# A change to a kernel

A Trainium2 kernel in raw Bass. Each change is traced through the code before it is run; then its result is given, and at the end why.

## The inputs

From the reference program:

~~~python
kernel_name = 'mk_prb_d1_jaxref_r8_fab4a4'
_drawn_inputs = setup_inputs
def setup_inputs(seed: int=0):
    np.random.seed(seed)
    _w = jnp.asarray
    def _L0_attn_setup():
        import jax, jax.numpy as jnp
        import numpy as np
        EPS = 1e-08
        GROUPS = 128
        def log_g(x):
            return jnp.where(x >= 0, jnp.log(jax.nn.relu(x) + 0.5 + EPS), -jax.nn.softplus(-x) + EPS)
        def grouped_linear(x, W):
            B, S, D = x.shape
            G = W.shape[0]
            xg = x.reshape(B, S, G, D // G)
            y = jnp.einsum('bsgi,goi->bsgo', xg, W)
            return y.reshape(B, S, -1)
        def parallel_scan_log(log_coeffs, log_values):
            a_star = jnp.cumsum(log_coeffs + EPS, axis=1)
            log_h0_plus_b_star = jax.lax.cumlogsumexp(log_values - a_star, axis=1)
            return jnp.exp(a_star + log_h0_plus_b_star)
        key = jax.random.key(seed)
        k_x, k_f, k_i, k_h = jax.random.split(key, 4)
        B, S, D, H = (4, 1024, 128, 128)
        din_g, dout_g = (D // GROUPS, H // GROUPS)
        fan_in = din_g
        bound = 1.0 / np.sqrt(fan_in)
        x_t = jax.random.normal(k_x, (B, S, D), dtype=jnp.float32)
        Wf = jax.random.uniform(k_f, (GROUPS, dout_g, din_g), jnp.float32, -bound, bound)
        Wi = jax.random.uniform(k_i, (GROUPS, dout_g, din_g), jnp.float32, -bound, bound)
        Wh = jax.random.uniform(k_h, (GROUPS, dout_g, din_g), jnp.float32, -bound, bound)
        return {'x_t': x_t, 'Wf': Wf, 'Wi': Wi, 'Wh': Wh}
    _L0_attn_in = _L0_attn_setup()
    def _L0_ffn_setup():
        import jax, jax.numpy as jnp
        import numpy as np
        TOP_K = 2
        key = jax.random.key(seed)
        ks = jax.random.split(key, 5)
        B, T, D, F, E = (4, 256, 128, 512, 8)
        s = 0.02
        return {'x': jax.random.normal(ks[0], (B, T, D), jnp.float32), 'gate_w': jax.random.normal(ks[1], (D, E), jnp.float32) * s, 'w1': jax.random.normal(ks[2], (E, D, F), jnp.float32) * s, 'w3': jax.random.normal(ks[3], (E, D, F), jnp.float32) * s, 'w2': jax.random.normal(ks[4], (E, F, D), jnp.float32) * s}
    _L0_ffn_in = _L0_ffn_setup()
    _d = {'L0_attn_x_t': _L0_attn_in['x_t'], 'L0_attn_Wf': _L0_attn_in['Wf'], 'L0_attn_Wi': _L0_attn_in['Wi'], 'L0_attn_Wh': _L0_attn_in['Wh'], 'L0_ffn_gate_w': _L0_ffn_in['gate_w'], 'L0_ffn_w1': _L0_ffn_in['w1'], 'L0_ffn_w3': _L0_ffn_in['w3'], 'L0_ffn_w2': _L0_ffn_in['w2']}
    _x0 = _d['L0_attn_x_t']
    _d['L0_attn_x_t'] = jax.random.normal(jax.random.fold_in(jax.random.key(seed), 1), (8, 256, 128), dtype=_x0.dtype)
    del _x0
    return _d
def setup_inputs(seed=0):
    import zlib
    import numpy as np
    out = dict(_drawn_inputs(seed))
    spreads = {}
    factors = {'L0_ffn_gate_w': 8.0,
     'L0_ffn_w1': 8.0,
     'L0_ffn_w3': 8.0,
     'L0_ffn_w2': 8.0,
     'L0_attn_Wf': 6.197,
     'L0_attn_Wi': 5.353}
    for name, (base, spread) in spreads.items():
        noise = np.random.default_rng([zlib.crc32(name.encode()), seed]).standard_normal(out[name].shape)
        drawn = base * np.exp(spread * noise) if base else spread * noise
        out[name] = jnp.asarray(drawn.astype(out[name].dtype))
    for name, factor in factors.items():
        out[name] = (out[name] * factor).astype(out[name].dtype)
    return out
~~~

## The kernel

This version passes the check below. Parts that the changes do not touch are left out, as marked.

~~~python
from contextlib import ExitStack
import concourse.bass as bass
from concourse import mybir
ALU = mybir.AluOpType
ACT = mybir.ActivationFunctionType
AX = mybir.AxisListType
F32 = mybir.dt.float32
F16 = mybir.dt.float16
BF16 = mybir.dt.bfloat16
I32 = mybir.dt.int32
F32R = mybir.dt.float32r
P = 128
TOP_K = 2
LN_EPS = 1e-5
EPS = 1e-8
# ... lines 16 to 21 stand in the diff
    B, S, D = x.shape
    E, _, F = w1.shape
    T = B * S
    NT = T // P
    FC = F // P
# ... lines 27 to 36 stand in the diff
            return ctx.enter_context(nc.sbuf_tensor(name, shape, dt))
# ... lines 38 to 47 stand in the diff
        ident = sb("ident", [P, P])
        before = sb("before", [P, P], BF16)
        ones = sb("ones", [P, P], BF16)
        expert_worth = sb("expert_worth", [P, E])
        block_edge = sb("block_edge", [P, NT])
        block_no = sb("block_no", [P, NB])
        slot_no = sb("slot_no", [P, P], F16)
        token_no1 = sb("token_no1", [P, NT])
# ... lines 56 to 62 stand in the diff
        root = sb("root", [P, NT])
        newton = sb("newton", [P, NT])
        rstd = sb("rstd", [P, NT])
        logits = sb("logits", [P, TOP_K, NT, E])
        hits = sb("hits", [P, NT, E])
        worth = sb("worth", [P, NT, E])
        best_worth = sb("best_worth", [P, NT])
        is_choice = sb("is_choice", [P, TOP_K, NT, E])
# ... lines 71 to 77 stand in the diff
        count = sb("count", [P, E])
        over_edge = sb("over_edge", [P, E, NT])
# ... lines 80 to 85 left out
        slot = sb("slot", [P, NSET])
        slot_i = sb("slot_i", [P, NSET], I32)
# ... lines 88 to 96 stand in the diff
        index = sb("index", [P, NB, 2], I32)
        passed = sb("passed", [1, NB, E])
# ... lines 99 to 123 stand in the diff
        consts_zero = sem("consts_zero")
        consts_ready = sem("consts_ready")
        minus_ready = sem("minus_ready")
        stats_ready = sem("stats_ready")
        moments_ready = sem("moments_ready")
        var_ready = sem("var_ready")
# ... lines 130 to 135 stand in the diff
        logits_ready = sem("logits_ready")
        routing_step = sem("routing_step")
        chosen_ready = sem("chosen_ready")
        counts_ready = sem("counts_ready")
        slot_ready = sem("slot_ready")
# ... lines 141 to 146 stand in the diff
        index_ready = sem("index_ready")
        expert_ready = sem("expert_ready")
        hi_ready = sem("hi_ready")
        lo_ready = sem("lo_ready")
        capped = sem("capped")
        exp_ready = sem("exp_ready")
        ln_ready = sem("ln_ready")
        hid_ready = sem("hid_ready")
        softplus_ready = sem("softplus_ready")
        diff_ready = sem("diff_ready")
        update_ready = sem("update_ready")
# ... lines 158 to 161 left out
        gathered = [sem(f"gathered{j}") for j in range(LOOP)]
        xgT_ps_ready = sem("xgT_ps_ready")
        xg_hi_ready = sem("xg_hi_ready")
        xg_lo_ready = sem("xg_lo_ready")
        gate_done = sem("gate_done")
        up_done = sem("up_done")
        silu_ready = sem("silu_ready")
        hb_ready = sem("hb_ready")
# ... lines 170 to 172 left out
        y_ps_ready = sem("y_ps_ready")
        yb_ready = sem("yb_ready")
        scattered = [sem(f"scattered{j}") for j in range(LOOP)]
        y_back = [sem(f"y_back{q}") for q in range(4)]
        first_added = sem("first_added")
        out_ready = sem("out_ready")
        out_stored = sem("out_stored")
# ... lines 180 to 185 stand in the diff
            return c if g is None else g * LOOP + c
        def need(eng, what, g, c):
            if g is not None:
                eng.wait_ge(what, g * LOOP + (c + 1))
            elif c >= 0:
                eng.wait_ge(what, c + 1)
        def landed(eng, what, g, c):
            turns = c // LOOP + 1
            if g is not None:
                eng.wait_ge(what[c % LOOP], g * 16 + 16 * turns)
            elif c >= 0:
                eng.wait_ge(what[c % LOOP], 16 * turns)
        def run_blocks(eng, body, lead):
            for b in range(lead):
                body(None, b)
            with eng.Fori(0, B) as g:
                for c in range(lead, lead + LOOP):
                    body(g, c)
            for b in range(lead + B * LOOP, NB):
                body(None, b)
        @block.sync
        def _(sp):
            for q in range(4):
                sp.dma_start(xs[:, q * QT:(q + 1) * QT, :], x_rows[:, q * QT:(q + 1) * QT, :]).then_inc(x_in[q], 16)
            sp.dma_start(gate_sb[:, :], gate_w).then_inc(cols_in, 16)
            for n, src in enumerate((Wf, Wi, Wh)):
# ... lines 212 to 218 stand in the diff
                else:
# ... lines 220 to 225 stand in the diff
            for q in range(4):
                for k in range(TOP_K):
                    rows = slice(k * T + q * QT * P, k * T + (q + 1) * QT * P)
                    sp.dma_start(y_back_at[k][:, q * QT:(q + 1) * QT, :],
                                 y_rows[rows, :].rearrange("(t p) d -> p t d", p=P)).then_inc(y_back[q], 16)
            for q in range(4):
                sp.wait_ge(out_ready, q + 1)
                sp.dma_start(out_rows[:, q * QT:(q + 1) * QT, :], base[:, q * QT:(q + 1) * QT, :]
                             ).then_inc(out_stored, 16)
            sp.wait_ge(out_stored, 64)
        @block.gpsimd
        def _(pool):
            nc.gpsimd.memset(ident[:, :], 0.0).then_inc(consts_zero, 1)
            nc.gpsimd.memset(before[:, :], 1.0).then_inc(consts_zero, 1)
            nc.gpsimd.memset(keep_going[:, :, :], 1.0).then_inc(consts_zero, 1)
            nc.gpsimd.memset(ones[:, :], 1.0).then_inc(consts_ready, 1)
            pool.wait_ge(consts_zero, 3)
            nc.gpsimd.affine_select(out=ident[:, :], in_=ident[:, :], compare_op=ALU.not_equal, fill=1.0,
                                    base=0, pattern=[[-1, P]], channel_multiplier=1).then_inc(consts_ready, 1)
            nc.gpsimd.affine_select(out=before[:, :], in_=before[:, :], compare_op=ALU.is_gt, fill=0.0,
                                    base=0, pattern=[[1, P]], channel_multiplier=-1).then_inc(consts_ready, 1)
            nc.gpsimd.memset(keep_going[:, :, 0:1], 0.0).then_inc(consts_ready, 1)
            for tile, pattern, start, per_partition in (
                    (expert_worth[:, :], [[-1, E]], E, 0), (block_edge[:, :], [[P, NT]], 0, 0),
                    (block_no[:, :], [[1, NB]], 0, 0), (slot_no[:, :], [[1, P]], 0, 0),
                    (token_no1[:, :], [[P, NT]], 1, 1), (dump_row[:, :], [[P, NB]], TOP_K * T + 1, 1)):
                nc.gpsimd.iota(tile, pattern, base=start, channel_multiplier=per_partition,
# ... lines 253 to 276 stand in the diff
            def scatter(b):
                need(pool, yb_ready, None, b)
                nc.gpsimd.indirect_dma_start(
                    y_rows, bass.IndirectOffsetOnAxis(ap=index[:, b, 1:2], axis=0), yb[:, b % LOOP, :], None
                ).then_inc(scattered[b % LOOP], 16)
            pool.wait_ge(index_ready, 1)
            pool.wait_ge(xn_stored, 16)
            for b in range(LOOP):
                gather(b)
            pool.wait_ge(index_ready, 2)
            for b in range(NB):
                if b + LOOP < NB:
                    gather(b + LOOP)
                if b >= 2:
                    scatter(b - 2)
            scatter(NB - 2)
            scatter(NB - 1)
        @block.scalar
        def _(act):
# ... lines 296 to 333 stand in the diff
                nc.scalar.activation(xg_hi[:, c % 2, :], xgT_ps, ACT.Copy).then_inc(xg_hi_ready, 1)
            def gate(g, c):
                need(act, gate_done, g, c)
                need(act, hb_ready, g, c - 2)
                nc.scalar.activation(silu[:, c % 2, :], gate_ps[c % 2][:, :], ACT.Silu).then_inc(silu_ready, 1)
            def hT_high(g, c):
# ... lines 340 to 363 stand in the diff
                for t in range(h * HT, (h + 1) * HT):
                    if t % QT == 0:
                        dve.wait_ge(x_in[t // QT], 16)
                    nc.vector.bn_stats(stats[:, t, :], xs[:, t, :]).then_inc(stats_ready, 1)
            def moments_of(h):
                for t in range(h * HT, (h + 1) * HT):
                    dve.wait_ge(stats_ready, t + 1)
                    nc.vector.bn_aggr(moments[:, t, :], stats[:, t, :]).then_inc(moments_ready, 1)
                dve.wait_ge(moments_ready, (h + 1) * HT)
                nc.vector.tensor_scalar(var[:, h * HT:(h + 1) * HT], moments[:, h * HT:(h + 1) * HT, 1], LN_EPS,
                                        None, ALU.add).then_inc(var_ready, 1)
            def normalised(h):
                at = slice(h * HT, (h + 1) * HT)
                dve.wait_ge(root_ready, h + 1)
                nc.vector.reciprocal(rstd[:, at], root[:, at]).then_inc(rstd_step, 1)
                dve.wait_ge(rstd_step, 4 * h + 1)
                nc.vector.tensor_tensor(newton[:, at], rstd[:, at], rstd[:, at], ALU.mult).then_inc(rstd_step, 1)
                dve.wait_ge(rstd_step, 4 * h + 2)
                nc.vector.scalar_tensor_tensor(out=newton[:, at], in0=var[:, at], scalar=-0.5, in1=newton[:, at],
                                               op0=ALU.mult, op1=ALU.mult).then_inc(rstd_step, 1)
                dve.wait_ge(rstd_step, 4 * h + 3)
# ... lines 385 to 392 stand in the diff
            moments_of(0)
            stats_of(1)
# ... lines 395 to 400 stand in the diff
            dve.wait_ge(logits_ready, 4)
            nc.vector.tensor_copy(flat(logits[:, 0, :, :]), logits_ps).then_inc(routing_step, 1)
            dve.wait_ge(routing_step, 1)
            for k in range(TOP_K):
                nc.vector.tensor_reduce(top_logit[:, k, :], logits[:, k, :, :], AX.X, ALU.max
                                        ).then_inc(routing_step, 1)
                dve.wait_ge(routing_step, 6 * k + 2)
                nc.vector.tensor_tensor(hits[:, :, :], logits[:, k, :, :], bcast(top_logit[:, k, :], [[1, NT], [0, E]]),
                                        ALU.is_equal).then_inc(routing_step, 1)
                dve.wait_ge(routing_step, 6 * k + 3)
                nc.vector.tensor_tensor(worth[:, :, :], hits[:, :, :], bcast(expert_worth[:, :], [[0, NT], [1, E]]),
                                        ALU.mult).then_inc(routing_step, 1)
                dve.wait_ge(routing_step, 6 * k + 4)
                nc.vector.tensor_reduce(best_worth[:, :], worth[:, :, :], AX.X, ALU.max).then_inc(routing_step, 1)
                dve.wait_ge(routing_step, 6 * k + 5)
                nc.vector.tensor_tensor(is_choice[:, k, :, :], worth[:, :, :],
                                        bcast(best_worth[:, :], [[1, NT], [0, E]]), ALU.is_equal
                                        ).then_inc(routing_step, 1)
                dve.wait_ge(routing_step, 6 * k + 6)
                if k == 0:
                    nc.vector.scalar_tensor_tensor(out=flat(logits[:, 1, :, :]), in0=flat(is_choice[:, 0, :, :]),
                                                   scalar=MASKED, in1=flat(logits[:, 0, :, :]), op0=ALU.mult,
                                                   op1=ALU.add).then_inc(routing_step, 1)
                    dve.wait_ge(routing_step, 7)
# ... lines 425 to 430 stand in the diff
            dve.wait_ge(routing_step, 13)
            nc.vector.tensor_tensor(over_edge[:, :, :], bcast(count[:, :], [[1, E], [0, NT]]),
                                    bcast(block_edge[:, :], [[0, E], [1, NT]]), ALU.is_gt).then_inc(routing_step, 1)
            dve.wait_ge(routing_step, 15)
            nc.vector.tensor_reduce(blocks[:, :], over_edge[:, :, :], AX.X, ALU.add).then_inc(routing_step, 1)
            dve.wait_ge(routing_step, 16)
            nc.vector.tensor_tensor_scan(blocks_end[:, :], ones[:, 0:E], blocks[:, :], 0.0, ALU.mult, ALU.add).then_inc(routing_step, 1)
            dve.wait_ge(routing_step, 17)
            nc.vector.tensor_tensor(first_block[:, :], blocks_end[:, :], blocks[:, :], ALU.subtract).then_inc(routing_step, 1)
            dve.wait_ge(routing_step, 18)
            nc.vector.tensor_scalar(run_add[:, :, 0], first_block[:, :], float(P), None, ALU.mult).then_inc(routing_step, 1)
# ... lines 442 to 447 left out
            nc.vector.tensor_tensor(slot_of[:, :, :], earlier_ps.rearrange("p (t e) -> p t e", e=E),
                                    tile_base[:, :, :].rearrange("p e t -> p t e"), ALU.add).then_inc(routing_step, 1)
            dve.wait_ge(routing_step, 21)
            nc.vector.tensor_tensor(picked[:, :, :, :].rearrange("p k t e -> p k (t e)"),
                                    is_choice[:, :, :, :].rearrange("p k t e -> p k (t e)"),
                                    bcast(slot_of[:, :, :], [[0, TOP_K], [1, NT * E]]), ALU.mult).then_inc(routing_step, 1)
            dve.wait_ge(routing_step, 22)
            nc.vector.tensor_reduce(slot[:, :].rearrange("p (k t) -> p k t", k=TOP_K), picked[:, :, :, :],
                                    AX.X, ALU.add).then_inc(routing_step, 1)
# ... lines 457 to 459 left out
            nc.vector.tensor_scalar(slot_row_i[:, :], slot_i[:, :], P - 1, None, ALU.bitwise_and).then_inc(slot_ready, 1)
# ... lines 461 to 473 stand in the diff
                                        ).then_inc(in_row_ready, 1)
            nc.vector.tensor_tensor(passed[:, :, :], bcast(block_no[0:1, :], [[1, NB], [0, E]]),
                                    bcast(first_block[0:1, :], [[0, NB], [1, E]]), ALU.is_ge).then_inc(routing_step, 1)
            dve.wait_ge(routing_step, 26)
# ... lines 478 to 487 stand in the diff
            nc.vector.scalar_tensor_tensor(out=empty[:, :], in0=any1[:, :], scalar=0.0, in1=dump_row[:, :],
                                           op0=ALU.is_equal, op1=ALU.mult).then_inc(routing_step, 1)
            nc.vector.scalar_tensor_tensor(out=dest_a[:, :], in0=any1[:, :], scalar=-1.0, in1=second[:, :],
# ... lines 491 to 509 stand in the diff
                nc.vector.tensor_tensor(xg_lo[:, c % 2, :], xgT_ps, xg_hi[:, c % 2, :].bitcast(F32), ALU.subtract
                                        ).then_inc(xg_lo_ready, 1)
            def gated(g, c):
# ... lines 513 to 541 stand in the diff
                tiles = bass.ds(r * (S // P), S // P)
                nc.vector.tensor_tensor(base[:, tiles, :], h_ps.rearrange("p (t d) -> p t d", d=D), xs[:, tiles, :],
# ... lines 544 to 590 stand in the diff
            logits_of(3)
            pe.wait_ge(chosen_ready, 1)
            picks = chosen[:, :, :].rearrange("p t e -> p (t e)")
            nc.tensor.matmul(earlier_ps, before[:, :], picks, start=True, stop=True)
            nc.tensor.matmul(total_ps, ones[:, :], picks, start=True, stop=True).then_inc(counts_ready, 1)
            pe.wait_ge(in_block_ready, 1)
            for k in range(TOP_K):
                for t in range(NT):
                    pe.wait_ge(in_row_ready, k * NT + t + 1)
# ... lines 600 to 625 stand in the diff
                for f in range(FC):
# ... lines 627 to 641 stand in the diff
                for t in range(S // P):
# ... lines 643 to 665 stand in the diff
    import numpy as _np
# ... lines 667 to 682 left out
~~~

## The check

Each version is built for the chip and then run in the instruction-level simulator with its race detector on. The run must end, and the outputs must be finite and agree with the reference within bounds. A version can fail by a data race, a semaphore race, a deadlock, NaN or inf, wrong values, a read of memory that it has not written, or a refusal by the build. The simulator fills memory that was never written with NaN and refuses most reads of bytes that still belong to an earlier tile.

## Change 1, to the kernel above

~~~diff
--- before.py
+++ after.py
@@ -16,6 +16,8 @@
 LOOP = 4
 GATE_CAP = 40.0
 MASKED = -3.0e38
+WARM_START = 110
+WARM_BLOCKS = 30
 def bcast(ap, pattern, offset=0):
     return bass.AP(ap.tensor, ap.offset + offset, [list(ap.ap[0])] + pattern)
 def mixed_layer(nc, x, Wf, Wi, Wh, gate_w, w1, w3, w2, out):
@@ -27,10 +29,10 @@
     NSET = TOP_K * NT
     NB = T * TOP_K // P + E - 1
     assert D == P and T <= 2 ** 11 and 2 * LOOP < NB and S == 2 * P
-    HALF = NT // 2
+    ROW = D + TOP_K
     x_rows = x.rearrange("b (h p) d -> p (b h) d", p=P)
     out_rows = out.rearrange("b (h p) d -> p (b h) d", p=P)
-    xn_rows = nc.dram_tensor("xn_rows", [T, D], F32).ap()
+    xn_rows = nc.dram_tensor("xn_rows", [T, ROW], F32).ap()
     y_rows = nc.dram_tensor("y_rows", [(TOP_K * NT + NB) * P, D], F32).ap()
     with ExitStack() as ctx:
         def sb(name, shape, dt=F32):
@@ -38,10 +40,9 @@
         def sem(name):
             return ctx.enter_context(nc.semaphore(name))
         W1, W3, W2 = 0, 1, 2
-        HALVES = 2
-        raw = sb("raw", [P, 3, E * F])
-        hi = sb("hi", [P, 3 * E * F], F32R)
-        lo = sb("lo", [P, 3 * E * F], F32R)
+        HI, LO = 0, 1
+        split = sb("split", [P, 2, 3 * E * F], F32R)
+        raw = split[:, LO, :].bitcast(F32)
         gate_sb = sb("gate_sb", [P, E])
         gru_cols = sb("gru_cols", [P, 3])
         minus_cols = sb("minus_cols", [P, 3])
@@ -56,7 +57,7 @@
         dump_row = sb("dump_row", [P, NB])
         keep_going = sb("keep_going", [P, E, NT])
         xs = sb("xs", [P, NT, D])
-        xn = sb("xn", [P, NT, D])
+        xn = sb("xn", [P, NT, ROW])
         stats = sb("stats", [P, NT, 6])
         moments = sb("moments", [P, NT, 2])
         var = sb("var", [P, NT])
@@ -71,7 +72,6 @@
         chosen = sb("chosen", [P, NT, E], BF16)
         top_logit = sb("top_logit", [P, TOP_K, NT])
         picked = sb("picked", [P, TOP_K, NT, E])
-        share = sb("share", [P, TOP_K, NT])
         gap = sb("gap", [P, NT])
         gap_exp = sb("gap_exp", [P, NT])
         gap_sum = sb("gap_sum", [P, NT])
@@ -88,9 +88,11 @@
         slot_block = sb("slot_block", [P, NSET], I32)
         slot_row_i = sb("slot_row_i", [P, NSET], I32)
         slot_row = sb("slot_row", [P, NSET])
+        in_row = sb("in_row", [P, NSET, P], F16)
         in_block = sb("in_block", [P, NSET, NB], F16)
         inv1 = sb("inv1", [P, TOP_K, NB])
         second = sb("second", [P, NB])
+        is_first = sb("is_first", [P, NB])
         any1 = sb("any1", [P, NB])
         empty = sb("empty", [P, NB])
         dest_a = sb("dest_a", [P, NB])
@@ -99,25 +101,27 @@
         expert_f = sb("expert_f", [1, NB])
         expert_at = sb("expert_at", [1, NB], I32)
         xnT = sb("xnT", [P, T])
-        f_part = xn[:, :, :].rearrange("p t d -> p (t d)")
-        base = xn
+        f_part = sb("f_part", [P, T])
+        base = xn[:, :, 0:D]
         i_part = sb("i_part", [P, T])
-        hid = raw[:, W1, 0:T]
-        relu_seq, keep_seq, value_seq, h_seq = (raw[:, W3, n * S:(n + 1) * S] for n in range(4))
-        xg = sb("xg", [P, LOOP, D])
+        hid = sb("hid", [P, T])
+        relu_seq, keep_seq, value_seq, h_seq = (sb(f"{what}_seq", [P, S]) for what in ("relu", "keep", "value", "h"))
+        xg = sb("xg", [P, LOOP, ROW])
         xg_hi = sb("xg_hi", [P, 2, P], F32R)
         xg_lo = sb("xg_lo", [P, 2, P], F32R)
-        silu, hb = (raw[:, W1, T + n * 2 * F:T + (n + 1) * 2 * F].rearrange("p (j f) -> p j f", j=2) for n in range(2))
+        silu = sb("silu", [P, 2, F])
+        hb = sb("hb", [P, 2, F])
         hT_hi = sb("hT_hi", [P, 2, F], F32R)
         hT_lo = sb("hT_lo", [P, 2, F], F32R)
+        slot_share = sb("slot_share", [P, 2])
         yb = sb("yb", [P, LOOP, D])
-        in_row = raw[:, W1, T:2 * T].bitcast(F16).rearrange("p (s r) -> p s r", r=P)
-        y_back_at = [raw[:, W2, k * T:(k + 1) * T].rearrange("p (t d) -> p t d", d=D) for k in range(TOP_K)]
+        y_back_at = [raw[:, k * T:(k + 1) * T].rearrange("p (t d) -> p t d", d=D) for k in range(TOP_K)]
         bank = [ctx.enter_context(nc.psum_tensor(f"bank{n}", [P, 512], F32)) for n in range(8)]
         gate_ps, up_ps, hT_ps = bank[0:2], bank[2:4], bank[4]
-        xgT_ps, y_ps, h_ps = bank[5][:, 0:P], bank[6][:, 0:P], bank[7][:, 0:S]
+        xgT_ps, y_ps, h_ps = bank[5][:, 0:P], bank[6][:, 0:2 * P], bank[7][:, 0:S]
         logits_ps, earlier_ps, total_ps = (bank[n][:, 0:NT * E] for n in (4, 5, 6))
         inverse_ps = bank[7][:, 0:TOP_K * NB]
+        idle_ps = bank[6][:, 2 * P:3 * P]
         x_in = [sem(f"x_in{q}") for q in range(4)]
         cols_in = sem("cols_in")
         raw_in = [sem(f"raw_in{n}") for n in range(6)]
@@ -130,6 +134,7 @@
         root_ready = sem("root_ready")
         rstd_step = sem("rstd_step")
         xn_ready = sem("xn_ready")
+        xn_rest_ready = sem("xn_rest_ready")
         xn_stored = sem("xn_stored")
         xnT_ps_ready = sem("xnT_ps_ready")
         xnT_ready = sem("xnT_ready")
@@ -141,6 +146,7 @@
         gap_ready = sem("gap_ready")
         gap_exp_ready = sem("gap_exp_ready")
         share_step = sem("share_step")
+        slot_share_ready = sem("slot_share_ready")
         in_row_ready = sem("in_row_ready")
         in_block_ready = sem("in_block_ready")
         inverse_ready = sem("inverse_ready")
@@ -180,6 +186,7 @@
         block = ctx.enter_context(nc.Block())
         QT = NT // 4
         HT = NT // 2
+        OWN = HT - 3
         RAW = 4 * F
         NCONST = 10
         def number(g, c):
@@ -212,7 +219,7 @@
                 sp.dma_start(gru_cols[:, n:n + 1], src.rearrange("g o i -> g (o i)")).then_inc(cols_in, 16)
             for n in range(6):
                 experts = slice(n % 2 * 4, n % 2 * 4 + 4)
-                dst = raw[:, n // 2, n % 2 * RAW:(n % 2 + 1) * RAW]
+                dst = raw[:, n * RAW:(n + 1) * RAW]
                 if n // 2 == W2:
                     sp.dma_start(dst.rearrange("p (e c d) -> p e c d", e=4, c=FC),
                                  w2[experts].rearrange("e (c p) d -> p e c d", p=P)).then_inc(raw_in[n], 16)
@@ -220,6 +227,8 @@
                     sp.dma_start(dst.rearrange("p (e f) -> p e f", e=4),
                                  (w1, w3)[n // 2][experts].rearrange("e p f -> p e f")).then_inc(raw_in[n], 16)
             sp.wait_ge(xn_ready, 2)
+            sp.wait_ge(xn_rest_ready, 2)
+            sp.wait_ge(share_step, 3)
             sp.dma_start(xn_rows.rearrange("(t p) d -> p t d", p=P), xn[:, :, :]).then_inc(xn_stored, 16)
             for b in range(NB - LOOP, NB):
                 landed(sp, scattered, None, b)
@@ -253,24 +262,23 @@
                                allow_small_or_imprecise_dtypes=True).then_inc(consts_ready, 1)
             pool.wait_ge(cols_in, 64)
             nc.gpsimd.tensor_scalar(minus_cols[:, :], gru_cols[:, :], -1.0, None, ALU.mult).then_inc(minus_ready, 1)
-            pool.wait_ge(xnT_ready, 4)
-            pool.wait_ge(minus_ready, 1)
-            pool.wait_ge(xn_stored, 16)
-            for n, part in enumerate((f_part, i_part[:, :])):
-                nc.gpsimd.tensor_scalar(part, xnT[:, :], minus_cols[:, n:n + 1], GATE_CAP, ALU.mult,
-                                        ALU.min).then_inc(capped, 1)
+            for h in range(2):
+                pool.wait_ge(rstd_step, 4 * h + 4)
+                for t in range(h * HT + OWN, (h + 1) * HT):
+                    last = nc.gpsimd.tensor_scalar(xn[:, t, 0:D], xs[:, t, :], moments[:, t, 0:1], rstd[:, t:t + 1],
+                                                   ALU.subtract, ALU.mult)
+                last.then_inc(xn_rest_ready, 1)
             def low_part(n):
                 pool.wait_ge(hi_ready, n + 1)
                 at = slice(n * RAW, (n + 1) * RAW)
-                nc.gpsimd.tensor_tensor(lo[:, at], raw[:, n // 2, n % 2 * RAW:(n % 2 + 1) * RAW],
-                                        hi[:, at].bitcast(F32), ALU.subtract).then_inc(lo_ready, 1)
-            low_part(0)
-            low_part(1)
-            for n in range(2, 6):
+                nc.gpsimd.tensor_tensor(split[:, LO, at], raw[:, n * RAW:(n + 1) * RAW],
+                                        split[:, HI, at].bitcast(F32), ALU.subtract).then_inc(lo_ready, 1)
+            for n in range(6):
                 low_part(n)
             def gather(b):
                 j = b % LOOP
                 need(pool, xgT_ps_ready, None, b - LOOP)
+                need(pool, slot_share_ready, None, b - LOOP)
                 nc.gpsimd.indirect_dma_start(
                     xg[:, j, :], None, xn_rows, bass.IndirectOffsetOnAxis(ap=index[:, b, 0:1], axis=0)
                 ).then_inc(gathered[j], 16)
@@ -296,38 +304,40 @@
             nc.scalar.preload_act_table(ACT.Sqrt)
             def high_part(n):
                 act.wait_ge(raw_in[n], 16)
-                nc.scalar.activation(hi[:, n * RAW:(n + 1) * RAW], raw[:, n // 2, n % 2 * RAW:(n % 2 + 1) * RAW],
+                nc.scalar.activation(split[:, HI, n * RAW:(n + 1) * RAW], raw[:, n * RAW:(n + 1) * RAW],
                                      ACT.Copy).then_inc(hi_ready, 1)
             def turned(q):
                 act.wait_ge(xnT_ps_ready, q + 1)
                 nc.scalar.activation(xnT[:, q * QT * P:(q + 1) * QT * P], bank[q][:, :], ACT.Copy
                                      ).then_inc(xnT_ready, 1)
-            for h in range(2):
+            def std_of(h):
                 act.wait_ge(var_ready, h + 1)
                 nc.scalar.activation(root[:, h * HT:(h + 1) * HT], var[:, h * HT:(h + 1) * HT], ACT.Sqrt
                                      ).then_inc(root_ready, 1)
+            std_of(0)
+            std_of(1)
             nc.scalar.preload_act_table_set("natural_log_exp_and_others")
-            for q in range(4):
-                turned(q)
+            turned(0)
+            turned(1)
             high_part(0)
-            high_part(1)
-            act.wait_ge(capped, 1)
-            nc.scalar.activation(f_part, f_part, ACT.Exp).then_inc(exp_ready, 1)
-            act.wait_ge(capped, 2)
-            nc.scalar.activation(i_part[:, :], i_part[:, :], ACT.Exp).then_inc(exp_ready, 1)
-            act.wait_ge(exp_ready, 1)
-            nc.scalar.activation(f_part, f_part, ACT.Ln, bias=1.0).then_inc(ln_ready, 1)
-            act.wait_ge(exp_ready, 2)
-            nc.scalar.activation(i_part[:, :], i_part[:, :], ACT.Ln, bias=1.0).then_inc(ln_ready, 1)
+            turned(2)
+            turned(3)
+            for n in range(1, 4):
+                high_part(n)
             act.wait_ge(gap_ready, 1)
             nc.scalar.activation(gap_exp[:, :], gap[:, :], ACT.Exp).then_inc(gap_exp_ready, 1)
-            for n in range(2, 6):
-                high_part(n)
+            high_part(4)
+            high_part(5)
+            act.wait_ge(capped, 8)
+            for part in (f_part[:, :], i_part[:, :]):
+                nc.scalar.activation(part, part, ACT.Exp).then_inc(exp_ready, 1)
+            for n, part in enumerate((f_part[:, :], i_part[:, :])):
+                act.wait_ge(exp_ready, n + 1)
+                nc.scalar.activation(part, part, ACT.Ln, bias=1.0).then_inc(ln_ready, 1)
             act.wait_ge(xnT_ready, 4)
-            act.wait_ge(lo_ready, 1)
-            nc.scalar.activation(hid, xnT[:, :], ACT.Sigmoid, scale=gru_cols[:, 2:3]).then_inc(hid_ready, 1)
+            nc.scalar.activation(hid[:, :], xnT[:, :], ACT.Sigmoid, scale=gru_cols[:, 2:3]).then_inc(hid_ready, 1)
             act.wait_ge(diff_ready, 1)
-            nc.scalar.activation(i_part[:, :], f_part, ACT.Sigmoid).then_inc(update_ready, 1)
+            nc.scalar.activation(i_part[:, :], f_part[:, :], ACT.Sigmoid).then_inc(update_ready, 1)
             def xg_high(g, c):
                 need(act, xgT_ps_ready, g, c)
                 need(act, up_done, g, c - 2)
@@ -340,24 +350,16 @@
                 need(act, hT_ps_ready, g, c)
                 need(act, y_ps_ready, g, c - 2)
                 nc.scalar.activation(hT_hi[:, c % 2, :], hT_ps[:, :], ACT.Copy).then_inc(hT_hi_ready, 1)
-            def result(g, c):
-                need(act, y_ps_ready, g, c)
-                landed(act, scattered, g, c - LOOP)
-                nc.scalar.activation(yb[:, c % LOOP, :], y_ps, ACT.Copy).then_inc(yb_ready, 1)
             def act_block(g, c):
                 if g is not None or c < NB - 1:
                     xg_high(g, c + 1)
                 gate(g, c)
                 if g is not None or c > 0:
                     hT_high(g, c - 1)
-                if g is not None or c > 1:
-                    result(g, c - 2)
             nc.scalar.preload_act_table(ACT.Silu)
             xg_high(None, 0)
-            run_blocks(act, act_block, LOOP + 2)
+            run_blocks(act, act_block, LOOP + 1)
             hT_high(None, NB - 1)
-            result(None, NB - 2)
-            result(None, NB - 1)
         @block.vector
         def _(dve):
             def stats_of(h):
@@ -385,8 +387,8 @@
                 nc.vector.scalar_tensor_tensor(out=rstd[:, at], in0=newton[:, at], scalar=1.5, in1=rstd[:, at],
                                                op0=ALU.add, op1=ALU.mult).then_inc(rstd_step, 1)
                 dve.wait_ge(rstd_step, 4 * h + 4)
-                for t in range(h * HT, (h + 1) * HT):
-                    last = nc.vector.tensor_scalar(xn[:, t, :], xs[:, t, :], moments[:, t, 0:1], rstd[:, t:t + 1],
+                for t in range(h * HT, h * HT + OWN):
+                    last = nc.vector.tensor_scalar(xn[:, t, 0:D], xs[:, t, :], moments[:, t, 0:1], rstd[:, t:t + 1],
                                                    ALU.subtract, ALU.mult)
                 last.then_inc(xn_ready, 1)
             stats_of(0)
@@ -395,6 +397,15 @@
             normalised(0)
             moments_of(1)
             normalised(1)
+            def capped_gates(q):
+                dve.wait_ge(xnT_ready, q + 1)
+                at = slice(q * QT * P, (q + 1) * QT * P)
+                for n, part in enumerate((f_part, i_part)):
+                    nc.vector.tensor_scalar(part[:, at], xnT[:, at], minus_cols[:, n:n + 1], GATE_CAP, ALU.mult,
+                                            ALU.min).then_inc(capped, 1)
+            dve.wait_ge(minus_ready, 1)
+            for q in range(3):
+                capped_gates(q)
             def flat(tile):
                 return tile.rearrange("p t e -> p (t e)")
             dve.wait_ge(consts_ready, NCONST)
@@ -425,6 +436,7 @@
             nc.vector.tensor_tensor(chosen[:, :, :], is_choice[:, 0, :, :], is_choice[:, 1, :, :], ALU.add
                                     ).then_inc(chosen_ready, 1)
             nc.vector.tensor_tensor(gap[:, :], top_logit[:, 1, :], top_logit[:, 0, :], ALU.subtract).then_inc(gap_ready, 1)
+            capped_gates(3)
             dve.wait_ge(counts_ready, 1)
             nc.vector.tensor_reduce(count[:, :], total_ps.rearrange("p (t e) -> p e t", e=E), AX.X, ALU.add).then_inc(routing_step, 1)
             nc.vector.tensor_copy(run_add[:, :, 1:NT], total_ps.rearrange("p (t e) -> p e t", e=E)[:, :, 0:NT - 1]).then_inc(routing_step, 1)
@@ -461,13 +473,18 @@
             nc.vector.tensor_scalar(slot_block[:, :], slot_i[:, :], 7, None, ALU.logical_shift_right).then_inc(slot_ready, 1)
             dve.wait_ge(slot_ready, 2)
             nc.vector.tensor_copy(slot_row[:, :], slot_row_i[:, :]).then_inc(slot_ready, 1)
+            dve.wait_ge(gap_exp_ready, 1)
+            nc.vector.tensor_scalar(gap_sum[:, :], gap_exp[:, :], 1.0, None, ALU.add).then_inc(share_step, 1)
+            dve.wait_ge(share_step, 1)
+            nc.vector.reciprocal(xn[:, :, D], gap_sum[:, :]).then_inc(share_step, 1)
+            dve.wait_ge(share_step, 2)
+            nc.vector.tensor_tensor(xn[:, :, D + 1], xn[:, :, D], gap_exp[:, :], ALU.mult).then_inc(share_step, 1)
             nc.vector.tensor_tensor(in_block[:, :, :], bcast(slot_block[:, :], [[1, NSET], [0, NB]]),
                                     bcast(block_no[:, :], [[0, NSET], [1, NB]]), ALU.is_equal).then_inc(routing_step, 1)
             dve.wait_ge(routing_step, 25)
             nc.vector.tensor_tensor(in_block[:, :, :].rearrange("p (k t) b -> p k t b", k=TOP_K),
                                     in_block[:, :, :].rearrange("p (k t) b -> p k t b", k=TOP_K),
                                     bcast(token_no1[:, :], [[0, TOP_K], [1, NT], [0, NB]]), ALU.mult).then_inc(in_block_ready, 1)
-            dve.wait_ge(lo_ready, 2)
             dve.wait_ge(slot_ready, 3)
             for n in range(NSET):
                 nc.vector.tensor_scalar(in_row[:, n, :], slot_no[:, :], slot_row[:, n:n + 1], None, ALU.is_equal
@@ -478,10 +495,16 @@
             nc.vector.tensor_reduce(expert_f[:, :], passed[:, :, :], AX.X, ALU.add).then_inc(routing_step, 1)
             dve.wait_ge(routing_step, 27)
             nc.vector.tensor_scalar(expert_at[:, :], expert_f[:, :], float(F), -float(F), ALU.mult, ALU.add).then_inc(expert_ready, 1)
+            def softplus(n, part):
+                dve.wait_ge(ln_ready, n + 1)
+                nc.vector.scalar_tensor_tensor(out=part, in0=xnT[:, :], scalar=minus_cols[:, n:n + 1],
+                                               in1=part, op0=ALU.mult, op1=ALU.max).then_inc(softplus_ready, 1)
+            softplus(0, f_part[:, :])
             dve.wait_ge(inverse_ready, 1)
             nc.vector.tensor_copy(inv1[:, :, :].rearrange("p k b -> p (k b)"), inverse_ps).then_inc(routing_step, 1)
             dve.wait_ge(routing_step, 28)
             nc.vector.tensor_tensor(any1[:, :], inv1[:, 0, :], inv1[:, 1, :], ALU.add).then_inc(routing_step, 1)
+            nc.vector.tensor_scalar(is_first[:, :], inv1[:, 1, :], 0.0, None, ALU.is_equal)
             nc.vector.tensor_scalar(second[:, :], inv1[:, 1, :], 0.0, float(T), ALU.is_gt, ALU.mult).then_inc(routing_step, 1)
             dve.wait_ge(routing_step, 30)
             nc.vector.tensor_scalar(index[:, :, 0], any1[:, :], -1.0, 0.0, ALU.add, ALU.max).then_inc(index_ready, 1)
@@ -491,19 +514,16 @@
                                            op0=ALU.add, op1=ALU.add).then_inc(routing_step, 1)
             dve.wait_ge(routing_step, 32)
             nc.vector.tensor_tensor(index[:, :, 1], dest_a[:, :], empty[:, :], ALU.add).then_inc(index_ready, 1)
-            dve.wait_ge(minus_ready, 1)
-            for n, part in enumerate((f_part, i_part[:, :])):
-                dve.wait_ge(ln_ready, n + 1)
-                nc.vector.scalar_tensor_tensor(out=part, in0=xnT[:, :], scalar=minus_cols[:, n:n + 1],
-                                               in1=part, op0=ALU.mult, op1=ALU.max).then_inc(softplus_ready, 1)
+            softplus(1, i_part[:, :])
             dve.wait_ge(softplus_ready, 2)
-            nc.vector.tensor_tensor(f_part, f_part, i_part[:, :], ALU.subtract).then_inc(diff_ready, 1)
-            dve.wait_ge(gap_exp_ready, 1)
-            nc.vector.tensor_scalar(gap_sum[:, :], gap_exp[:, :], 1.0, None, ALU.add).then_inc(share_step, 1)
-            dve.wait_ge(share_step, 1)
-            nc.vector.reciprocal(share[:, 0, :], gap_sum[:, :]).then_inc(share_step, 1)
-            dve.wait_ge(share_step, 2)
-            nc.vector.tensor_tensor(share[:, 1, :], share[:, 0, :], gap_exp[:, :], ALU.mult).then_inc(share_step, 1)
+            nc.vector.tensor_tensor(f_part[:, :], f_part[:, :], i_part[:, :], ALU.subtract).then_inc(diff_ready, 1)
+            def share_of(g, c):
+                landed(dve, gathered, g, c)
+                need(dve, hb_ready, g, c - 2)
+                nc.vector.scalar_tensor_tensor(out=slot_share[:, c % 2:c % 2 + 1], in0=xg[:, c % LOOP, D:D + 1],
+                                               scalar=is_first[:, bass.ds(number(g, c), 1)],
+                                               in1=xg[:, c % LOOP, D + 1:D + 2], op0=ALU.mult, op1=ALU.max
+                                               ).then_inc(slot_share_ready, 1)
             def xg_low(g, c):
                 need(dve, xg_hi_ready, g, c)
                 need(dve, up_done, g, c - 2)
@@ -513,29 +533,36 @@
                 need(dve, up_done, g, c)
                 need(dve, silu_ready, g, c)
                 need(dve, hT_ps_ready, g, c - 2)
-                nc.vector.tensor_tensor(hb[:, c % 2, :], silu[:, c % 2, :], up_ps[c % 2][:, :], ALU.mult
-                                        ).then_inc(hb_ready, 1)
+                need(dve, slot_share_ready, g, c)
+                nc.vector.scalar_tensor_tensor(out=hb[:, c % 2, :], in0=silu[:, c % 2, :],
+                                               scalar=slot_share[:, c % 2:c % 2 + 1], in1=up_ps[c % 2][:, :],
+                                               op0=ALU.mult, op1=ALU.mult).then_inc(hb_ready, 1)
             def hT_low(g, c):
                 need(dve, hT_hi_ready, g, c)
                 need(dve, y_ps_ready, g, c - 2)
                 nc.vector.tensor_tensor(hT_lo[:, c % 2, :], hT_ps[:, :], hT_hi[:, c % 2, :].bitcast(F32), ALU.subtract
                                         ).then_inc(hT_lo_ready, 1)
+            def result(g, c):
+                need(dve, y_ps_ready, g, c)
+                landed(dve, scattered, g, c - LOOP)
+                nc.vector.tensor_reduce(yb[:, c % LOOP, :], y_ps.rearrange("p (n d) -> p d n", n=2), AX.X, ALU.add
+                                        ).then_inc(yb_ready, 1)
             def gated_update(r):
                 seq = bass.ds(r * S, S)
-                nc.vector.tensor_scalar(relu_seq, xnT[:, seq], gru_cols[:, 2:3], 0.0, ALU.mult, ALU.max
+                nc.vector.tensor_scalar(relu_seq[:, :], xnT[:, seq], gru_cols[:, 2:3], 0.0, ALU.mult, ALU.max
                                         ).then_inc(seq_step, 1)
-                nc.vector.tensor_scalar(keep_seq, i_part[:, seq], -1.0 - EPS, 1.0 + EPS, ALU.mult, ALU.add
+                nc.vector.tensor_scalar(keep_seq[:, :], i_part[:, seq], -1.0 - EPS, 1.0 + EPS, ALU.mult, ALU.add
                                         ).then_inc(seq_step, 1)
                 dve.wait_ge(seq_step, r * 4 + 2)
-                nc.vector.scalar_tensor_tensor(out=value_seq, in0=hid[:, seq], scalar=0.5 + EPS, in1=relu_seq,
+                nc.vector.scalar_tensor_tensor(out=value_seq[:, :], in0=hid[:, seq], scalar=0.5 + EPS, in1=relu_seq[:, :],
                                                op0=ALU.min, op1=ALU.add).then_inc(seq_step, 1)
             def scanned(r):
                 seq = bass.ds(r * S, S)
                 dve.wait_ge(seq_step, r * 4 + 3)
-                nc.vector.tensor_tensor(value_seq, value_seq, i_part[:, seq], ALU.mult
+                nc.vector.tensor_tensor(value_seq[:, :], value_seq[:, :], i_part[:, seq], ALU.mult
                                         ).then_inc(seq_step, 1)
                 dve.wait_ge(seq_step, r * 4 + 4)
-                nc.vector.tensor_tensor_scan(h_seq, keep_seq, value_seq, 0.0, ALU.mult, ALU.add
+                nc.vector.tensor_tensor_scan(h_seq[:, :], keep_seq[:, :], value_seq[:, :], 0.0, ALU.mult, ALU.add
                                              ).then_inc(h_seq_ready, 1)
             def added(r):
                 dve.wait_ge(h_ps_ready, r + 1)
@@ -544,47 +571,55 @@
                                         ALU.add).then_inc(base_ready, 1)
             def dve_block(g, c):
                 if g is not None or c < NB - 1:
+                    share_of(g, c + 1)
                     xg_low(g, c + 1)
+                if g is not None and c % LOOP == 2:
+                    gated_update(g)
                 if g is not None and c % LOOP == 1:
-                    gated_update(g)
-                if g is not None and c % LOOP == 2:
-                    scanned(g)
-                if g is not None and c % LOOP == 0:
                     added(g)
                 gated(g, c)
                 if g is not None or c > 0:
                     hT_low(g, c - 1)
+                if g is not None or c > 1:
+                    result(g, c - 2)
+                if g is not None and c % LOOP == 2:
+                    scanned(g)
             dve.wait_ge(hid_ready, 1)
             dve.wait_ge(update_ready, 1)
+            share_of(None, 0)
             xg_low(None, 0)
-            run_blocks(dve, dve_block, LOOP + 1)
+            run_blocks(dve, dve_block, LOOP + 2)
             hT_low(None, NB - 1)
-            dve.wait_ge(share_step, 3)
+            result(None, NB - 2)
+            result(None, NB - 1)
             dve.wait_ge(base_ready, B)
             for q in range(4):
+                tiles = slice(q * QT, (q + 1) * QT)
                 dve.wait_ge(y_back[q], 32)
-                for k in range(TOP_K):
-                    if k == 1:
-                        dve.wait_ge(first_added, q + 1)
-                    for t in range(q * QT, (q + 1) * QT):
-                        last = nc.vector.scalar_tensor_tensor(out=base[:, t, :], in0=y_back_at[k][:, t, :],
-                                                              scalar=share[:, k, t:t + 1], in1=base[:, t, :],
-                                                              op0=ALU.mult, op1=ALU.add)
-                    last.then_inc(first_added if k == 0 else out_ready, 1)
+                nc.vector.tensor_tensor(base[:, tiles, :], base[:, tiles, :], y_back_at[0][:, tiles, :], ALU.add
+                                        ).then_inc(first_added, 1)
+                dve.wait_ge(first_added, q + 1)
+                nc.vector.tensor_tensor(base[:, tiles, :], base[:, tiles, :], y_back_at[1][:, tiles, :], ALU.add
+                                        ).then_inc(out_ready, 1)
         @block.tensor
         def _(pe):
             pe.wait_ge(consts_ready, NCONST)
             pe.wait_ge(cols_in, 64)
+            def stay_warm(count):
+                for _ in range(count):
+                    nc.tensor.matmul(idle_ps, ones[:, :], before[:, :], start=True, stop=True)
             def logits_of(q):
                 pe.wait_ge(xnT_ready, q + 1)
                 for t in range(q * QT, (q + 1) * QT):
                     last = nc.tensor.matmul(logits_ps[:, t * E:(t + 1) * E], xnT[:, t * P:(t + 1) * P], gate_sb[:, :],
                                             start=True, stop=True)
                 last.then_inc(logits_ready, 1)
+            stay_warm(WARM_START)
             for q in range(4):
                 pe.wait_ge(xn_ready, q // 2 + 1)
+                pe.wait_ge(xn_rest_ready, q // 2 + 1)
                 for t in range(q * QT, (q + 1) * QT):
-                    last = nc.tensor.transpose(bank[q][:, (t % QT) * P:(t % QT + 1) * P], xn[:, t, :], ident[:, :])
+                    last = nc.tensor.transpose(bank[q][:, (t % QT) * P:(t % QT + 1) * P], xn[:, t, 0:D], ident[:, :])
                 last.then_inc(xnT_ps_ready, 1)
                 if q > 0:
                     logits_of(q - 1)
@@ -600,26 +635,26 @@
                     last = nc.tensor.matmul(inverse_ps[:, k * NB:(k + 1) * NB], in_row[:, k * NT + t, :],
                                             in_block[:, k * NT + t, :], start=(t == 0), stop=(t == NT - 1))
             last.then_inc(inverse_ready, 1)
+            stay_warm(WARM_BLOCKS)
             def weights_of(g, c):
                 return pe.value_load(expert_at[0:1, bass.ds(number(g, c), 1)], min_val=0, max_val=(E - 1) * F)
-            def product(out_ps, x_hi, x_lo, at, width, start, stop):
-                nc.tensor.matmul(out_ps, x_hi, hi[:, bass.ds(at, width)], start=start, stop=False)
-                nc.tensor.matmul(out_ps, x_hi, lo[:, bass.ds(at, width)], start=False, stop=False)
-                return nc.tensor.matmul(out_ps, x_lo, hi[:, bass.ds(at, width)], start=False, stop=stop)
+            def weights(part, at, width):
+                return split[:, part, bass.ds(at, width)]
+            def product(out_ps, j, at):
+                nc.tensor.matmul(out_ps, xg_hi[:, j, :], weights(HI, at, F), start=True, stop=False)
+                nc.tensor.matmul(out_ps, xg_hi[:, j, :], weights(LO, at, F), start=False, stop=False)
+                return nc.tensor.matmul(out_ps, xg_lo[:, j, :], weights(HI, at, F), start=False, stop=True)
             def turn_x(g, c):
                 landed(pe, gathered, g, c)
                 need(pe, xg_lo_ready, g, c - 1)
-                nc.tensor.transpose(xgT_ps, xg[:, c % LOOP, :], ident[:, :]).then_inc(xgT_ps_ready, 1)
-            def up(g, c):
+                nc.tensor.transpose(xgT_ps, xg[:, c % LOOP, 0:D], ident[:, :]).then_inc(xgT_ps_ready, 1)
+            def up(g, c, at):
                 j = c % 2
-                at = weights_of(g, c)
                 need(pe, xg_lo_ready, g, c)
                 need(pe, silu_ready, g, c - 2)
                 need(pe, hb_ready, g, c - 2)
-                product(gate_ps[j][:, :], xg_hi[:, j, :], xg_lo[:, j, :], at + W1 * E * F, F, True, True
-                        ).then_inc(gate_done, 1)
-                product(up_ps[j][:, :], xg_hi[:, j, :], xg_lo[:, j, :], at + W3 * E * F, F, True, True
-                        ).then_inc(up_done, 1)
+                product(gate_ps[j][:, :], j, at + W1 * E * F).then_inc(gate_done, 1)
+                product(up_ps[j][:, :], j, at + W3 * E * F).then_inc(up_done, 1)
             def turn_h(g, c):
                 need(pe, hb_ready, g, c)
                 need(pe, hT_lo_ready, g, c - 1)
@@ -627,15 +662,17 @@
                     last = nc.tensor.transpose(hT_ps[:, f * P:(f + 1) * P], hb[:, c % 2, f * P:(f + 1) * P],
                                                ident[:, :])
                 last.then_inc(hT_ps_ready, 1)
-            def down(g, c):
+            def down(g, c, at):
                 j = c % 2
-                at = weights_of(g, c)
                 need(pe, hT_lo_ready, g, c)
                 need(pe, yb_ready, g, c - 1)
                 for f in range(FC):
                     rows = slice(f * P, (f + 1) * P)
-                    last = product(y_ps, hT_hi[:, j, rows], hT_lo[:, j, rows], at + (W2 * E * F + f * D), D,
-                                   f == 0, f == FC - 1)
+                    w_at = at + (W2 * E * F + f * D)
+                    nc.tensor.matmul(y_ps.rearrange("p (n d) -> p n d", n=2), hT_hi[:, j, rows],
+                                     split[:, :, bass.ds(w_at, D)], start=(f == 0), stop=False)
+                    last = nc.tensor.matmul(y_ps[:, P:2 * P], hT_lo[:, j, rows], weights(HI, w_at, D),
+                                            start=False, stop=(f == FC - 1))
                 last.then_inc(y_ps_ready, 1)
             def turn_seq(r):
                 pe.wait_ge(h_seq_ready, r + 1)
@@ -643,23 +680,28 @@
                     last = nc.tensor.transpose(h_ps[:, t * P:(t + 1) * P], h_seq[:, t * P:(t + 1) * P], ident[:, :])
                 last.then_inc(h_ps_ready, 1)
             def pe_block(g, c):
+                if g is not None or c > 1:
+                    turn_h(g, c - 2)
+                if g is not None or c > 2:
+                    down_at = weights_of(g, c - 3)
+                up_at = weights_of(g, c)
+                if g is not None or c > 2:
+                    down(g, c - 3, down_at)
                 if g is not None or c < NB - 1:
                     turn_x(g, c + 1)
-                up(g, c)
+                up(g, c, up_at)
                 if g is not None and c % LOOP == 3:
                     turn_seq(g)
-                if g is not None or c > 0:
-                    turn_h(g, c - 1)
-                if g is not None or c > 1:
-                    down(g, c - 2)
             pe.wait_ge(expert_ready, 1)
             pe.wait_ge(index_ready, 1)
             pe.wait_ge(lo_ready, 6)
             turn_x(None, 0)
             run_blocks(pe, pe_block, LOOP)
+            turn_h(None, NB - 2)
+            down(None, NB - 3, weights_of(None, NB - 3))
             turn_h(None, NB - 1)
-            down(None, NB - 2)
-            down(None, NB - 1)
+            down(None, NB - 2, weights_of(None, NB - 2))
+            down(None, NB - 1, weights_of(None, NB - 1))
 _INS = ['L0_attn_x_t', 'L0_attn_Wf', 'L0_attn_Wi', 'L0_attn_Wh', 'L0_ffn_gate_w', 'L0_ffn_w1', 'L0_ffn_w3', 'L0_ffn_w2']
 _OUTS = [((8, 256, 128), 'float32')]
 def kernel(**inputs):
~~~

### Trace

1. The diff, in order.
- Constants: WARM_START, WARM_BLOCKS, ROW=130; `xn_rows` and `xn` gain two columns.
- `raw`/`hi`/`lo` become `split`, with `raw` over the LO half; `share` goes.
- `in_row`, `f_part`, `hid`, the seq tiles, `silu` and `hb` get own storage; `is_first` and `slot_share` are new.
- `y_ps` becomes 256 columns of bank 6, with `idle_ps` beside it.
- SP: the `xn` store gets two more waits. Pool: takes part of normalising; gathers get one more wait.
- ACT: reordered, loses `result`. DVE: takes capping, shares, `result`; final sums simplified.
- PE: warm-up matmuls, a two-part down product, `turn_h` and `down` one block later.

2. Sizes: T=2048, S=256, NT=16, HT=8, OWN=5, NB=39, RAW=2048. `split` holds 2*12288*4 = 98304 bytes where three tensors held 147456. The new separate tiles add about 36 KiB, less than the 48 KiB freed. Space shrinks.

3. Does `raw` over LO destroy data? Half n lands in `raw[:, n*RAW:(n+1)*RAW]`; the old offset n//2*4096 + n%2*2048 is the same number. ACT waits `raw_in[n]`, writes HI, increments `hi_ready`; Pool waits n+1 and subtracts in place on identical addresses. PE waits `lo_ready` 6. The return DMA overwrites LO 0:4096 only after the last four scatters land; scatter 38 follows `yb_ready` 39, hence the last `down`. Ordered.

4. Normalising. DVE writes tiles 0-4 and 8-12, Pool 5-7 and 13-15. Pool waits `rstd_step` 4 and 8, which follow the moments and the x loads on DVE. PE waits both `xn_ready` and `xn_rest_ready`; SP does too. Pool computes `minus_cols` before this loop, so DVE's `minus_ready` wait closes.

5. Shares. DVE writes `xn[:, :, D]`, waits, then D+1, reaching `share_step` 3; SP waits it before storing. All 130 columns are then written. `base` aliases columns 0:128: `added` waits `h_ps_ready`, which follows PE's landed gathers, which follow Pool's `xn_stored` wait. The store has finished reading.

6. Is `is_first` visible to its reader, having no increment? `second` is issued after it and brings `routing_step` to 30 (28 copy, 29 any1, 30 second), and DVE waits 30. The Trainium skill's PSUM page states VectorE's queue is strict FIFO, and the earlier `last.then_inc` groups use that same completion cover. The counter numbers are unchanged.
Values: a first-choice slot gives max(1*share0, share1)=share0, since gap is at most 0; a second-choice slot gives max(0, share1)=share1. Empty slots gather row 0 and go to dump rows. Scaling `hb` scales y linearly, so the plain final adds match.

7. Startup cycles. ACT: roots, turned 0-1, high 0, turned 2-3, high 1-3, gap, high 4-5, `capped` 8. DVE makes six caps needing `xnT_ready` 3, then routes, issues gap, then makes the last two caps. The total is 8. DVE's `gap_exp_ready` wait needs only gap and raw DMAs. `softplus(0)` needs `ln_ready` 1, whose inputs DVE has already issued. `hid` reads `gru_cols` after `capped`, hence after `cols_in` through `minus_ready`. `in_row` no longer aliases raw, so removing `lo_ready` 2 loses nothing.

8. Warm-up: 110 matmuls follow `consts_ready` 10 (ones, two selects, keep_going, six iotas). They write bank 6 columns 256:384, touched by nobody else then. The second run of 30 shares the bank with `total_ps`; PE has waited `in_row_ready` 32, issued on DVE after both `total_ps` reads. No collision, and no open group whose bits get cleared.

9. Down product, f=0: `start=True` covers 256 columns; hi*hi goes to 0:128 and hi*lo to 128:256. The next matmul adds lo*hi into 128:256 with bits set. Later f use `start=False`. Does the missing `stop` on 0:128 matter? The PSUM page says that on hardware last_mm has no observable effect, and that hardware allows a synchronised read of a partial sum. DVE reduces over n and sums both parts. Largest address: 3584+8192+384+128 = 12288, the exact end. `down` waits `yb_ready` c-1, so the bank is free.

10. Pipeline, first trips. PE block 0: `turn_x(1)` needs `xg_lo` 0, issued before DVE's loop; then `up(0)`. Block 2 starts with `turn_h(0)`, block 3 has `down(0)`. DVE block 2's `result(0)` needs PE block 3: `turn_h(1)` needs hb 1 and `hT_lo` 0, both from DVE block 1. No loop.
Middle, g=0: DVE lead 6 gives c=6..9. Block 6: `hT_low(5)` needs `turn_h(5)` at the start of PE block 7; `result(4)` needs `down(4)` there, with `hT_lo` 4 and `yb` 3 from DVE block 5. `scanned(0)` then releases `turn_seq(0)` at the end of PE block 7, before `added(0)` in DVE block 8.
`landed(scattered, g, c-6)` at c=6 asks slot 0 for 16: scatter 0. Correct.

11. Last trips. DVE loops end at block 37, ACT at 36, PE at 35, each finishing to 38. PE tail: `turn_h(37)`, `down(36)`, `turn_h(38)`, `down(37)`, `down(38)`. DVE block 38 needs `turn_h(37)` and `down(36)`, then hT_low(38) needs `turn_h(38)`, whose `hT_lo` 37 is done. The tail drains.

12. Reuse. `xg` slot j is read by PE and by `share_of`; the gather waits both counters for b-4. Pool's gather b+4 waits share b, from DVE block b-1; its scatter b-2 waits `result(b-2)`. `slot_share` c%2 waits `hb_ready` c-1. `h_ps` is rewritten for r+1 only after `h_seq_ready` r+2, which DVE gives after `added(r)`. `h_seq` is rewritten after DVE saw `h_ps_ready` r+1. `keep_seq` closes by the same chain.

13. Legality: `gated` reads one PSUM input; Pool touches only SBUF; `result` writes fp32 SBUF. `scalar=is_first[:, bass.ds(...)]` is a register-offset [P,1] scalar; the Trainium skill does not say this is barred. It stays the main build uncertainty.

14. Weighing: no fault was met. The riskiest new access is DVE's `share_of` read of `xg` columns 128:130, closed by `landed(dve, gathered, ...)` and the gather's `slot_share_ready` wait. The forecast is a pass.

Verdict before the run: it passes the check (chance of passing: 84 in 100).

### Result

The version passed the check.

## Why change 1 passed

A near version failed with a data race:

~~~text
PsumBankConflict: PSUM bank conflict (core 0): DVE READ(bank7) and the earlier PE WRITE(bank7) both use PSUM bank 7, partitions 0-31, and nothing orders them: the earlier instruction is PE instruction #202 and engine DVE is only synchronized with PE instructions through #176.
Prior Instruction I-1356 :  PE Matmult out=[dt.float32@bank7_set+256:[[512, 128], [1, 128]]] in=[dt.bfloat16@before_set:[[128, 128], [1, 128]], dt.bfloat16@ones_set:[[128, 128], [1, 128]]] start_tensor_calc=True stop_tensor_calc=True tile_size=(128, 128) tile_position=(0, 0) 
[cut]
~~~

From that version to this one:

~~~diff
--- before.py
+++ after.py
@@ -122,5 +122,5 @@
         logits_ps, earlier_ps, total_ps = (bank[n][:, 0:NT * E] for n in (4, 5, 6))
         inverse_ps = bank[7][:, 0:TOP_K * NB]
-        idle_ps = bank[7][:, 2 * P:3 * P]
+        idle_ps = bank[6][:, 2 * P:3 * P]
         x_in = [sem(f"x_in{q}") for q in range(4)]
         cols_in = sem("cols_in")
@@ -279,4 +279,5 @@
                 j = b % LOOP
                 need(pool, xgT_ps_ready, None, b - LOOP)
+                need(pool, slot_share_ready, None, b - LOOP)
                 nc.gpsimd.indirect_dma_start(
                     xg[:, j, :], None, xn_rows, bass.IndirectOffsetOnAxis(ap=index[:, b, 0:1], axis=0)
@@ -573,9 +574,7 @@
                     share_of(g, c + 1)
                     xg_low(g, c + 1)
+                if g is not None and c % LOOP == 2:
+                    gated_update(g)
                 if g is not None and c % LOOP == 1:
-                    gated_update(g)
-                if g is not None and c % LOOP == 2:
-                    scanned(g)
-                if g is not None and c % LOOP == 0:
                     added(g)
                 gated(g, c)
@@ -584,4 +583,6 @@
                 if g is not None or c > 1:
                     result(g, c - 2)
+                if g is not None and c % LOOP == 2:
+                    scanned(g)
             dve.wait_ge(hid_ready, 1)
             dve.wait_ge(update_ready, 1)
~~~

Easiest to break was the second warm-up, `stay_warm(WARM_BLOCKS)`. Its 30 matmuls follow the one carrying `inverse_ready` and signal nothing themselves, so no wait covers them when DVE goes past `dve.wait_ge(inverse_ready, 1)` and copies `inverse_ps` out of bank 7.

The near version had `idle_ps = bank[7][:, 2 * P:3 * P]`. Its message names a PE write at `bank7_set+256` with `before` and `ones` as operands, against a DVE read of bank 7: PE #202, DVE synchronised only through #176. The DVE instruction is not printed; likely it is the `inverse_ps` copy. Disjoint columns do not help: the message faults the shared bank, and the PSUM page says two engines on one bank and quadrant collide whatever the address.

`idle_ps = bank[6][:, 2 * P:3 * P]` keeps it right. DVE's earlier bank 6 reads, both of `total_ps`, precede its `in_row` writes, and PE waits for `in_row_ready` 32 before the last inverse matmul, hence before the warm-up. DVE's next bank 6 read is `result`, behind `y_ps_ready`, raised by a PE matmul issued after the warm-up; the TensorE page says matmuls complete in program order.

On a chip. No chip run of this version is shown, and a pass in the simulator leaves that open.

The trace in hindsight. The forecast was right. Step 8 decided it: it placed the 30 matmuls in bank 6, after both `total_ps` reads, by `in_row_ready` 32. It did not mention the later `result` read, which `y_ps_ready` covers. Step 10 is false at "before `added(0)` in DVE block 8": `added` runs at `c % LOOP == 1`, and with lead 6 the loop covers 6 to 9, so it is block 9. The order after `turn_seq(0)` in PE block 7 still holds. The pass settles the doubt of step 13 over the `is_first` scalar with a register offset for the build. Step 14 named the `xg` read as riskiest, while the near failure lay in the warm-up's bank.

To carry over. When filler matmuls are added after the matmul that signals a group, check that their PSUM bank is not one another engine reads on that signal; separate columns of the bank are not enough.
